# Graph attention layer, then two nucleus-attention and graph-diffusion steps

A Trainium2 kernel in Tile, and a series of changes to it. Each change is traced through the code, then its result is given.

The kernel works on 2708 nodes in 22 row tiles of up to 128 rows, first through a graph attention layer and then through two steps `s`. In each step `search` runs on one pair of tiles to find its kept attention weights, while `attended` multiplies the previous pair's weights with `va`. Alongside, `part` queues graph-diffusion work for quads of up to four tiles: PE sums `product` and `through` matmuls in the up to four PSUM tiles of `half`, and ACT copies them out. The first step writes the results through `split_rows` to `fhl_d` and `bhl_d`, which the second step reads back. Lists of closures (`fills`, `others`, `looks`, `pending`) set the order in which this work is issued under `tc.manual_schedule`, and Tile adds the waits and hands out the slots of each tag.

## The inputs

The reference program's inputs, by name, type and shape:

~~~text
x: float32 [2708, 512]
adj: float32 [2708, 2708]
L0_gnn_W: float32 [8, 512, 64]
L0_gnn_b: float32 [8, 64]
L0_gnn_a_self: float32 [8, 64]
L0_gnn_a_neigh: float32 [8, 64]
L1_gnn_W1: float32 [512, 64]
L1_gnn_W2: float32 [64, 64]
L1_gnn_W3: float32 [512, 64]
L1_gnn_U1: float32 [2, 512, 512]
L1_gnn_U2: float32 [2, 512, 512]
L1_gnn_U3: float32 [2, 512, 512]
L1_gnn_gamma: float32 [512]
L1_gnn_beta: float32 [512]
~~~

## The kernel

This version passes the check below. Parts that the changes do not touch are left out, as marked.

~~~python
import math
from contextlib import ExitStack
import concourse.bass as bass
import concourse.tile as tile
from concourse import mybir
from concourse.masks import make_identity
from concourse._compat import with_exitstack
F32 = mybir.dt.float32
BF16 = mybir.dt.bfloat16
I32 = mybir.dt.int32
U8 = mybir.dt.uint8
F32R = mybir.dt.float32r
AF = mybir.ActivationFunctionType
OP = mybir.AluOpType
AX = mybir.AxisListType
PSUM = bass.MemoryType.PSUM
DRAM = bass.MemoryType.DRAM
PE = mybir.EngineType.PE
ACT = mybir.EngineType.Activation
DVE = mybir.EngineType.DVE
SP = mybir.EngineType.SP
P = 128
LEAKY_ALPHA = 0.2
LN_EPS = 1e-5
P_NUC = 0.9
X_LO = math.exp(-4.0)
X_HI = 1.003
BISECT_STEPS = 28
GUESS = ((0.715, -0.82, 0.4), (0.711, -0.798, 0.392))
ABOUT = (0.88, 1.0, 1.12)
CURVE = 0.4
CAP = 0.06
AIM = (4.0, 8.0)
ROUNDS = (2, 4)
MORE_ROUNDS = 3
NEXT = (8, 16)
TINY = 2.0 ** -80
ROUND = 1.5 * 2.0 ** 23
# ... lines 39 to 58 left out
):
    nc = tc.nc
    N, D = x.shape
    H, _, DH = w_gat.shape
    DA = w1.shape[1]
    STEPS = u1.shape[0]
    assert D == H * DH == 512 and STEPS == 2 and DA == 64
    KD = D // P
    NT = -(-N // P)
    rows = [min(P, N - i * P) for i in range(NT)]
    cols = [slice(i * P, i * P + rows[i]) for i in range(NT)]
    NFULL = N // P
    NCH = -(-N // 512)
    CW = -(-(-(-N // NCH)) // 4) * 4
    chunks = [(c, min(c + CW, N)) for c in range(0, N, CW)]
    TG = 4
    tgroups = [list(range(g, min(g + TG, NT))) for g in range(0, NT, TG)]
    G = 2
    pairs = [list(range(g, min(g + G, NT))) for g in range(0, NT, G)]
    quads = [list(range(g, min(g + 2 * G, NT))) for g in range(0, NT, 2 * G)]
    dram = ctx.enter_context(tc.tile_pool(name="dram", bufs=1, space=DRAM))
    const = ctx.enter_context(tc.tile_pool(name="const", bufs=1))
    xb_d = dram.tile([N, D], F32, name="xb_d")
    va_d = dram.tile([N, D], F32, name="va_d")
    y_d = dram.tile([N, D], F32, name="y_d")
    kq_d = [dram.tile([P, 2, NT * P], F32, name=f"kq_d{s}") for s in range(STEPS)]
    s_d = dram.tile([NT * P, NT * P], F32, name="s_d")
    vhl_d = dram.tile([NT * P, 2, D], F32, name="vhl_d")
    fhl_d = dram.tile([NT * P, 2, D], F32, name="fhl_d")
    bhl_d = dram.tile([NT * P, 2, D], F32, name="bhl_d")
    tt_d = [dram.tile([P, KD, 2 * G * P], F32, name=f"tt_d{i}") for i in range(len(quads))]
    xa_d = dram.tile([N, D], F32, name="xa_d")
    en_d = dram.tile([H, N], F32, name="en_d")
    rank_d = dram.tile([NT * P], BF16, name="rank_d")
    ident = const.tile([P, P], F32, name="ident")
    make_identity(nc, ident)
    nhalf = const.tile([P, 1], F32, name="nhalf")
    nc.vector.memset(nhalf, -0.5)
    rsum = const.tile([P, NT], F32, name="rsum")
    csum = const.tile([P, NT], F32, name="csum")
    rinv = const.tile([P, NT], F32, name="rinv")
    cinv = const.tile([P, NT], F32, name="cinv")
    ratio = const.tile([P, NT], F32, name="ratio")
    def row_bcast(ap, n):
        return bass.AP(tensor=ap.tensor, offset=ap.offset, ap=[[0, P], [1, n]])
    def moments(pool, src, pr):
        st = pool.tile([P, 6], F32, name="ln_st")
        mv = pool.tile([P, 2], F32, name="ln_mv")
        rs = pool.tile([P, 1], F32, name="ln_rs")
        nc.vector.bn_stats(st[:pr], src)
        nc.vector.bn_aggr(mv[:pr], st[:pr])
        nc.gpsimd.tensor_scalar(rs[:pr], mv[:pr, 1:2], LN_EPS, None, op0=OP.add)
        nc.gpsimd.tensor_tensor(rs[:pr], rs[:pr], nhalf[:pr], OP.pow)
        return mv[:pr, 0:1], rs[:pr]
    def transposed(pool, psum, src, pr, name):
        pt = psum.tile([P, KD, P], F32, name="t")
        for k in range(KD):
            nc.tensor.transpose(pt[:, k, :pr], src[:pr, k * P:(k + 1) * P], ident[:pr, :pr])
        dst = pool.tile([P, KD, P], F32, name=name)
        nc.scalar.copy(dst[:, :, :pr], pt[:, :, :pr])
        return dst
    kw = const.tile([P, KD, 2 * DA], F32, name="kw")
    def project(pool, pk, v_t, t, s, bufs=None):
# ... lines 122 to 124 left out
        big = pool.tile([P, P], F32, name="kq_b", bufs=bufs)
        hl = pool.tile([P, 2, P], F32, name="kq_hl", bufs=bufs)
# ... lines 127 to 135 left out
    def split_rows(pool, eng, x, t, to):
        pr = rows[t]
        hl = pool.tile([P, 2, D], F32, name="split_hl")
        if pr < P:
            nc.gpsimd.memset(hl, 0.0)
        nc.vector.tensor_scalar(hl[:pr, 0].bitcast(I32), x.bitcast(I32), -4096, None, op0=OP.bitwise_and)
        eng.tensor_tensor(hl[:pr, 1], x, hl[:pr, 0], op=OP.subtract)
        nc.gpsimd.dma_start(out=to[t * P:(t + 1) * P], in_=hl)
    C = 1.0 - LEAKY_ALPHA
    DV = DH + 1
    HG = 4
    hgroups = [list(range(g, min(g + HG, H))) for g in range(0, H, HG)]
    NB = -(-NT // TG)
# ... lines 149 to 152 left out
    with ExitStack() as l0:
        big = l0.enter_context(tc.tile_pool(name="l0", bufs=1))
        fw = big.tile([P, NT, H, DV], F32, name="fw")
        kk = big.tile([P, NT, H], F32, name="kk")
        b_b = big.tile([P, D], F32, name="b_b")
        fsum = big.tile([P, D], F32, name="fsum")
        lone = big.tile([P, NT], F32, name="lone")
        lone_n = big.tile([P, NT], F32, name="lone_n")
        cpart = big.tile([P, NT, len(tchunks)], F32, name="cpart")
        nc.sync.dma_start(out=b_b, in_=row_bcast(b_gat, D))
        beta_b = big.tile([P, D], F32, name="beta_b")
        nc.sync.dma_start(out=beta_b, in_=row_bcast(beta, D))
        with tc.tile_pool(name="l0w", bufs=1) as wp, tc.tile_pool(name="l0p", bufs=2) as pp, \
                tc.tile_pool(name="l0ps", bufs=2, space=PSUM) as ps:
            def cleared(t):
                pr = rows[t]
                xt = pp.tile([P, D], F32, name="xt", bufs=3)
                nc.sync.dma_start(out=xt[:pr], in_=x[cols[t], :])
                h = pp.tile([P, D], F32, name="h", bufs=3)
                mean, rs = moments(pp, xt[:pr], pr)
                nc.vector.tensor_scalar(h[:pr], xt[:pr], mean, rs, op0=OP.subtract, op1=OP.mult)
                nc.gpsimd.tensor_scalar(h[:pr], h[:pr], 0.0, None, op0=OP.max)
                return h
            hts = [cleared(t) for t in range(min(2, NT))]
            w_sb = wp.tile([P, KD, D], F32, name="w_sb")
# ... lines 178 to 182 left out
            wa = wp.tile([P, KD, 2 * H], F32, name="wa")
            for i, vec in enumerate((a_self, a_neigh)):
                v_b = pp.tile([P, D], F32, name="v_b")
                nc.sync.dma_start(out=v_b, in_=row_bcast(vec, D))
                for k in range(KD):
                    prod = pp.tile([P, D], F32, name="prod")
# ... lines 189 to 193 left out
            w1_sb = wp.tile([P, KD, DA], F32, name="w1_sb")
            w2_sb = wp.tile([DA, DA], F32, name="w2_sb")
            w1_t = wp.tile([DA, KD, P], F32, name="w1_t")
            nc.sync.dma_start(out=w1_sb, in_=w1.rearrange("(k p) a -> p k a", p=P))
            nc.sync.dma_start(out=w2_sb, in_=w2)
            pw_t = ps.tile([P, KD, P], F32, name="tp")[:DA]
# ... lines 200 to 202 left out
            pw = ps.tile([P, D], F32, name="pf")[:, :KD * DA].rearrange("p (k a) -> p k a", k=KD)
# ... lines 204 to 206 left out
            hs = wp.tile([P, KD, NT], F32, name="hs")
            for t in range(NT):
                pr = rows[t]
                h = hts[t]
                pt = ps.tile([P, KD, P], F32, name="tp")
                h_t = pp.tile([P, KD, P], F32, name="h_t")
# ... lines 213 to 219 left out
                pf = ps.tile([P, D], F32, name="pf")
                pe = ps.tile([P, 2 * H], F32, name="pe")
# ... lines 222 to 229 left out
                if t % TG == 0:
                    es = pp.tile([P, TG, H], F32, name="es")
# ... lines 232 to 234 left out
                if t % TG == TG - 1 or t == NT - 1:
                    pr_t = ps.tile([TG * H, P], F32, name="pr_t")
                    nc.tensor.transpose(pr_t, es.rearrange("p t h -> p (t h)"), ident)
                    r_t = pp.tile([TG * H, P], F32, name="r_t")
# ... lines 239 to 245 left out
            hsum = wp.tile([P, KD], F32, name="hsum")
            nc.vector.tensor_reduce(hsum, hs, axis=AX.X, op=OP.add)
            psum_f = ps.tile([P, D], F32, name="pf")
            for k in range(KD):
                hsum_b = pp.tile([P, P], F32, name="hsum_b")
# ... lines 251 to 254 left out
        adjp = l0.enter_context(tc.tile_pool(name="l0adj", bufs=2))
        rbp = l0.enter_context(tc.tile_pool(name="l0r", bufs=2))
        tp = l0.enter_context(tc.tile_pool(name="l0t", bufs=10))
        work = l0.enter_context(tc.tile_pool(name="l0work", bufs=2))
        small = l0.enter_context(tc.tile_pool(name="l0small", bufs=3))
        halves = l0.enter_context(tc.tile_pool(name="l0halves", bufs=1))
        ps_o = l0.enter_context(tc.tile_pool(name="l0pso", bufs=6, space=PSUM))
        ps_t = l0.enter_context(tc.tile_pool(name="l0pst", bufs=1, space=PSUM))
        def row_sums(t):
            pr = rows[t]
            arow = adjp.tile([P, N], F32, name="arow", bufs=1)
            nc.sync.dma_start(out=arow[:pr], in_=adj[cols[t], :])
            nc.scalar.activation(arow[:pr], arow[:pr], AF.Copy, accum_out=rsum[:pr, t:t + 1])
            nc.gpsimd.tensor_scalar(lone[:pr, t:t + 1], rsum[:pr, t:t + 1], 0.0, None, op0=OP.is_equal)
            nc.gpsimd.tensor_scalar(lone_n[:pr, t:t + 1], lone[:pr, t:t + 1], float(N), None, op0=OP.mult)
        def shares(grp, n0, cw):
            r_b = rbp.tile([P, HG, 512], F32, name="r_b")
            nc.sync.dma_start(
                out=r_b[:, :len(grp), :cw],
                in_=bass.AP(tensor=en_d.tensor, offset=en_d.offset + grp[0] * N + n0,
                            ap=[[0, P], [N, len(grp)], [1, cw]]))
            return r_b
        def finished(t, o_t, c0, bank, final):
# ... lines 278 to 280 left out
            def turned():
                xt = work.tile([P, D], F32, name="xt0", bufs=3)
                nc.sync.dma_start(out=xt[:pr], in_=x[cols[t], :])
                held.append(xt)
                for g, grp in enumerate(hgroups):
                    pn = bank(g)
                    pns.append(pn[:, :HG * DV].rearrange("p (h d) -> p h d", h=HG))
                    for i, hd in enumerate(grp):
                        nc.tensor.transpose(pns[g][:pr, i, :], o_t[:, hd, c0:c0 + pr], ident[:DV, :DV])
            def shared():
                den = small.tile([P, H], F32, name="den")
                rden = small.tile([P, H], F32, name="rden")
                o = work.tile([P, D], F32, name="o", bufs=3)
# ... lines 294 to 306 left out
            def normed():
                xt, o = held
                nc.vector.scalar_tensor_tensor(o[:pr], o[:pr], 0.0, xt[:pr], op0=OP.max, op1=OP.add)
                if final:
                    nc.vector.tensor_copy(xt[:pr], o[:pr])
                held.extend(moments(small, o[:pr], pr))
                if not final:
                    with_beta(o)
            def with_beta(o):
                xt = held[0]
                nc.gpsimd.tensor_add(xt[:pr], o[:pr], beta_b[:pr])
                nc.gpsimd.dma_start(out=xb_d[cols[t], :], in_=xt[:pr])
            def cleared():
                _, o, mean, rs = held
                v = work.tile([P, D], F32, name="v", bufs=3)
                held.append(v)
                nc.vector.tensor_scalar(o[:pr], o[:pr], mean, rs, op0=OP.subtract, op1=OP.mult)
                nc.scalar.activation(v[:pr], o[:pr], AF.Relu)
                nc.gpsimd.dma_start(out=va_d[cols[t], :], in_=v[:pr])
            def asked():
                v = held[4]
                pt = bank(0).rearrange("p (k d) -> p k d", k=KD)
                for k in range(KD):
                    nc.tensor.transpose(pt[:, k, :pr], v[:pr, k * P:(k + 1) * P], ident[:pr, :pr])
                v_t = work.tile([P, KD, P], F32, name="v_t", bufs=2)
                nc.scalar.copy(v_t[:, :, :pr], pt[:, :, :pr])
                if not final:
                    split_rows(halves, nc.gpsimd, v[:pr], t, vhl_d)
                project(halves, bank(1), v_t, t, 0, bufs=TG)
            def rest():
                split_rows(halves, nc.vector, held[4][:pr], t, vhl_d)
                with_beta(held[0])
            return [turned, shared, normed, cleared, asked] + [rest] * final
        later = {}
        for ci, tiles in enumerate(tchunks):
# ... lines 342 to 345 left out
            for t in range(NT):
                pr = rows[t]
                a_c.append(adjp.tile([P, 512], F32, name="a_c", bufs=NT + 2))
                nc.sync.dma_start(out=a_c[t][:pr, :cw], in_=adj_t[cols[t], n0:n1])
                s_c = small.tile([P, 512], F32R, name="s_c", bufs=4)
# ... lines 351 to 362 left out
            o_t = work.tile([DV, H, 512], F32, name="o_t", bufs=1)
            for grp, r_b in zip(hgroups, r_bs):
                po = [ps_o.tile([P, 512], F32, name="po")[:DV] for _ in grp]
                for t in range(NT):
                    pr = rows[t]
                    for i, hd in enumerate(grp):
                        e = tp.tile([P, 512], F32, name="e")
# ... lines 370 to 378 left out
            for i, t in enumerate(tiles):
                if final:
                    bank = lambda g: ps_o.tile([P, 512], F32, name="po")
                else:
                    bank = lambda g: ps_t.tile([P, 512], F32, name=f"pn{g}")
# ... lines 384 to 400 left out
    sides = const.tile([P, 2, G], F32, name="sides")
    nc.vector.memset(sides[:, 0], 0.0)
    nc.vector.memset(sides[:, 1], 1.0)
    powers = const.tile([P, STEPS, 2, G], F32, name="powers")
# ... lines 405 to 407 left out
    about = const.tile([P, STEPS, len(ABOUT), G], F32, name="about")
# ... lines 409 to 411 left out
    weights = const.tile([P, G + 1], F32, name="weights")
    for i in range(G + 1):
        nc.vector.memset(weights[:, i:i + 1], float(1 << i))
    NA = len(ABOUT)
    down = const.tile([P, 1], F32, name="down")
    below_d = const.tile([P, P], BF16, name="below_d")
    with tc.tile_pool(name="ramps", bufs=1) as pool:
        ones = pool.tile([P, P], F32, name="ones")
        across = pool.tile([P, P], F32, name="across")
# ... lines 421 to 424 left out
    class Logits:
        def __init__(self, pools, s, grp, keys, rank):
            self.pools, self.s, self.grp, self.keys, self.rank = pools, s, grp, keys, rank
            self.p = []
        def queries(self):
            _, small, _ = self.pools
            self.q = []
            for t in self.grp:
                q = small.tile([P, 2, P], F32R, name="q_t", bufs=2 * G)
                for i in range(2):
                    nc.sync.dma_start(out=q[i * DA:(i + 1) * DA].bitcast(F32),
                                      in_=kq_d[self.s][DA:, :, t * P:(t + 1) * P])
                self.q.append(q)
        def products(self):
            wide, small, ps_l = self.pools
            for q, t in zip(self.q, self.grp):
                pr = rows[t]
                p = wide.tile([P, N], F32, name="p", bufs=4)
                for c0, c1 in chunks:
                    pl = ps_l.tile([P, 512], F32, name="t")
                    for i in range(2):
                        nc.tensor.matmul(pl[:, :c1 - c0], lhsT=q[:, i], rhs=self.keys[:, c0:c1],
                                         start=(i == 0), stop=(i == 1))
                    nc.scalar.copy(p[:pr, c0:c1], pl[:pr, :c1 - c0])
                self.p.append(p)
        def exp(self, looks=True):
# ... lines 451 to 453 left out
            self.sums = small.tile([P, 2, G], F32, name="sums")
            self.tot, self.half = self.sums[:, 0], self.sums[:, 1]
            self.pts = small.tile([P, NA, 3, G], F32, name="pts")
            self.th = small.tile([P, NA, G], F32, name="th_a")
            self.thr, self.top, self.cap = (small.tile([P, G], F32, name=n) for n in ("thr", "top", "cap"))
            self.nth = small.tile([P, NA, G], F32, name="nth", bufs=1)
            self.above = small.tile([P, NA, G], F32, name="above", bufs=1)
            self.signs = small.tile([P, NA, G], F32, name="signs", bufs=1)
# ... lines 462 to 465 left out
            nmx = small.tile([P, 2, G], F32, name="nmx1")
# ... lines 467 to 469 left out
            def over(i, func, **kw):
                pr = rows[self.grp[i]]
                junk = small.tile([P, N], U8, name="junk_a", bufs=1)
                nc.scalar.activation(junk[:pr], self.p[i][:pr], func, **kw)
            def root(i, pr):
                nc.scalar.mul(nmx[:pr, 1, i:i + 1], nmx[:pr, 0, i:i + 1], 0.5)
                over(i, AF.Exp, scale=0.5, bias=nmx[:pr, 1, i:i + 1], accum_out=self.half[:pr, i:i + 1])
            def full(i, pr):
                nc.scalar.activation(self.p[i][:pr], self.p[i][:pr], AF.Exp, bias=nmx[:pr, 0, i:i + 1],
                                     accum_out=self.tot[:pr, i:i + 1])
            def points():
                x0 = small.tile([P, 2, G], F32, name="x0")
# ... lines 482 to 492 left out
            def masses():
                gp.tensor_scalar(self.signs, self.signs, 0.5, 0.5 * N, op0=OP.mult, op1=OP.add)
                gp.tensor_tensor(self.signs, self.signs, self.th, op=OP.mult)
                gp.tensor_tensor(self.pts[:, :, 2], self.signs, self.above, op=OP.add)
# ... lines 497 to 500 left out
            if looks:
                steps.append(lambda: None)
                for i, t in enumerate(self.grp):
                    for j in range(NA):
                        for func, to in ((AF.Relu, self.above), (AF.Sign, self.signs)):
                            def look(i=i, j=j, pr=rows[t], func=func, to=to):
                                over(i, func, bias=self.nth[:pr, j, i:i + 1], accum_out=to[:pr, j, i:i + 1])
                            steps.append(look)
                steps.append(masses)
            return steps
    def search(lg, looked, early, late):
# ... lines 512 to 515 left out
        junk = wide.tile([P, -(-N // 4) * 2], F32, name="junk", bufs=1)
        junk_b = junk.bitcast(BF16)[:, :N]
        keep = [wide.tile([P, N], F32, name="keep") for _ in tiles]
        def vec(name, *shape, dtype=F32):
            return small.tile([P, *shape, G], dtype, name=name, bufs=1)
# ... lines 521 to 526 left out
        def aim(dst, th):
            v.scalar_tensor_tensor(dst, th, AIM[s], lg.cap, op0=OP.mult, op1=OP.min)
            v.scalar_tensor_tensor(dst, tot, 1.0 - P_NUC + CURVE, dst, op0=OP.mult, op1=OP.add)
            v.reciprocal(dst, dst)
        def mass(i, pr, th, dst):
            v.scalar_tensor_tensor(junk_b[:pr], ps_[i][:pr], th, ps_[i][:pr],
                                   op0=OP.is_ge, op1=OP.mult, accum_out=dst)
# ... lines 534 to 594 left out
        def choose():
            v.tensor_tensor(low, ends[:, 0, 2], thr, op=OP.is_lt)
            v.tensor_copy(kept[:, 0], ends[:, 1, 0])
            v.tensor_copy(kept[:, 1], ends[:, 1, 2])
            v.copy_predicated(kept[:, 0], low, ends[:, 0, 0])
            v.copy_predicated(kept[:, 1], low, ends[:, 0, 2])
            v.tensor_mul(th, kept[:, 0], kept[:, 0])
            v.tensor_mul(th, th, th)
        choose()
        vn = small.tile([P, G, nx], F32, name="vn", bufs=1)
        sn = small.tile([P, G, nx], F32, name="sn", bufs=1)
        left = vec("left")
        eighth = small.tile([P, G, nx // 8], F32, name="eighth", bufs=1)
        cut = vec("cut")
        den = small.tile([P, G], F32, name="den1")
# ... lines 610 to 614 left out
        flag = small.tile([P, 32], F32, name="flag", bufs=1)
        flag_t = small.tile([P, 32], F32, name="flag_t", bufs=1)
        code = small.tile([P, 1], F32, name="code", bufs=1)
        code_i = small.tile([P, 1], I32, name="code_i", bufs=1)
# ... lines 619 to 622 left out
        def kept_from(i, pr):
            v.scalar_tensor_tensor(keep[i][:pr], ps_[i][:pr], cut[:pr, i:i + 1], ps_[i][:pr],
                                   op0=OP.is_ge, op1=OP.mult, accum_out=den[:pr, i:i + 1])
        def kept_ranked(i, pr):
            v.tensor_scalar(junk_b[:pr], lg.rank[:pr], room[:pr, i:i + 1], TINY, op0=OP.is_ge, op1=OP.mult)
            v.scalar_tensor_tensor(junk_b[:pr], ps_[i][:pr], cut[:pr, i:i + 1], junk_b[:pr],
                                   op0=OP.subtract, op1=OP.is_ge)
            v.scalar_tensor_tensor(keep[i][:pr], junk_b[:pr], 1.0, ps_[i][:pr],
                                   op0=OP.mult, op1=OP.mult, accum_out=den[:pr, i:i + 1])
# ... lines 632 to 681 left out
        def finish(go):
# ... lines 683 to 694 left out
            rest = small.tile([P, G, nx], F32, name="rest", bufs=1)
# ... lines 696 to 745 left out
        def branch(go):
# ... lines 747 to 761 left out
            for arm in tc.Switch({DVE: what}, (1 << G) + 1):
                if 0 < arm < 1 << G:
                    ties([x for x in tiles if arm >> x[0] & 1])
                elif arm == 1 << G and go == 0:
                    rounds(MORE_ROUNDS)
                    choose()
                    finish(1)
                elif arm == 1 << G and go == 1:
                    v.copy_predicated(th, short, vn[:, :, nx - 1])
                    v.copy_predicated(kept[:, 1], short, den)
# ... lines 772 to 776 left out
        rden = small.tile([P, G], F32, name="rden1")
        v.reciprocal(rden, den)
        return keep, rden
    big = ctx.enter_context(tc.tile_pool(name="big", bufs=1))
    va = big.tile([P, NT, D], F32, name="va")
    keys = big.tile([P, N], F32R, name="keys")
    for s in range(STEPS):
        last = s == STEPS - 1
        with ExitStack() as st:
            wide = st.enter_context(tc.tile_pool(name=f"s{s}wide", bufs=2, reuse_waits="tile"))
            sp = st.enter_context(tc.tile_pool(name=f"s{s}sp", bufs=4 if last else 3, reuse_waits="tile"))
            work = st.enter_context(tc.tile_pool(name=f"s{s}work", bufs=2, reuse_waits="tile"))
            up = st.enter_context(tc.tile_pool(name=f"s{s}u", bufs=2, reuse_waits="tile"))
            parts = None if last else st.enter_context(tc.tile_pool(name=f"s{s}parts", bufs=2, reuse_waits="tile"))
            small = st.enter_context(tc.tile_pool(name=f"s{s}small", bufs=2, reuse_waits="tile"))
            ps_t = st.enter_context(tc.tile_pool(name=f"s{s}pst", bufs=2, space=PSUM, reuse_waits="tile"))
            ps_a = st.enter_context(tc.tile_pool(name=f"s{s}psa", bufs=2, space=PSUM, reuse_waits="tile"))
            ps_s = st.enter_context(tc.tile_pool(name=f"s{s}pss", bufs=1, space=PSUM, reuse_waits="tile"))
# ... lines 795 to 798 left out
            if last:
                also = st.enter_context(tc.tile_pool(name="s1also", bufs=1))
            rank = also.tile([P, N], BF16, name="rank") if last else None
            def values():
                for t in range(NT):
                    nc.sync.dma_start(out=va[:rows[t], t, :], in_=(xa_d if last else va_d)[cols[t], :])
            if last:
                g_b = also.tile([P, D], F32, name="g_b")
                nc.sync.dma_start(out=g_b, in_=row_bcast(gamma, D))
            def part(half, b):
                if b // 2 >= len(quads):
                    return []
                quad = quads[b // 2]
                first = b % 2 == 0
                w = len(quad) * P
                hl_d = (fhl_d if first else bhl_d) if last else vhl_d
                steps = []
                def product(c):
                    if c == 0:
                        half[:] = [ps_s.tile([P, D], F32, name=f"q{i}") for i in range(len(quad) if last else KD)]
                        if last and first:
                            across_t.append(work.tile([P, KD, 2 * G * P], F32, name="tt", bufs=1))
                            nc.sync.dma_start(out=across_t[-1][:, :, :w], in_=tt_d[b // 2][:, :, :w])
                    hl = sp.tile([P, 2, D], F32R, name="hl", bufs=3)
                    nc.sync.dma_start(out=hl.bitcast(F32), in_=hl_d[c * P:(c + 1) * P])
                    s_r = sp.tile([P, 2 * G * P], F32R, name="s_r")
                    nc.sync.dma_start(out=s_r[:, :w].bitcast(F32),
                                      in_=s_d[c * P:(c + 1) * P, quad[0] * P:quad[0] * P + w])
                    for j in range(len(half)):
                        for h in range(2):
                            if last:
                                nc.tensor.matmul(half[j], lhsT=s_r[:, j * P:(j + 1) * P], rhs=hl[:, h],
                                                 start=(c == 0 and h == 0), stop=(c == NT - 1 and h == 1))
                            else:
                                nc.tensor.matmul(half[j][:, :w], lhsT=hl[:, h, j * P:(j + 1) * P], rhs=s_r[:, :w],
                                                 start=(c == 0 and h == 0), stop=(c == NT - 1 and h == 1))
                def across():
                    tt = work.tile([P, KD, 2 * G * P], F32, name="tt", bufs=1)
                    for k in range(KD):
                        nc.scalar.copy(tt[:, k, :w], half[k][:, :w])
                    nc.gpsimd.dma_start(out=tt_d[b // 2][:, :, :w], in_=tt[:, :, :w])
                    across_t.append(tt)
                def through(u, k, start):
                    if start and k == 0:
                        half[:] = [ps_s.tile([P, D], F32, name=f"q{i}") for i in range(len(quad))]
                    u_k = up.tile([P, D], F32, name="u_k", bufs=4 if last else 3)
                    nc.sync.dma_start(out=u_k, in_=u[k * P:(k + 1) * P, :])
                    for j in range(len(quad)):
                        nc.tensor.matmul(half[j], lhsT=across_t[-1][:, k, j * P:(j + 1) * P], rhs=u_k,
                                         start=(start and k == 0), stop=(start and k == KD - 1))
                def scaled(inv, to, now):
                    paced(pending, len(pending))
                    for j, t in enumerate(quad):
                        pr = rows[t]
                        x = work.tile([P, D], F32, name="xe", bufs=4)
                        nc.scalar.activation(x[:pr], half[j][:pr], AF.Copy, scale=inv[:pr, t:t + 1])
                        pending.append(lambda x=x, t=t, pr=pr: split_rows(parts, nc.vector, x[:pr], t, to))
                    if now:
                        paced(pending, len(pending))
                def summed(j, inv):
                    t = quad[j]
                    pr = rows[t]
                    if first:
                        z = work.tile([P, D], F32, name="z", bufs=6)
                        nc.sync.dma_start(out=z[:pr], in_=y_d[cols[t], :])
                        spread_z[t] = z
                    x = work.tile([P, D], F32, name="xe", bufs=2)
                    nc.scalar.activation(x[:pr], half[j][:pr], AF.Copy, scale=inv[:pr, t:t + 1])
                    z = spread_z[t]
                    nc.gpsimd.tensor_tensor(z[:pr], z[:pr], x[:pr], op=OP.add)
                js = range(len(quad))
                if last:
                    u, inv = (u1[0], rinv) if first else (u2[0], cinv)
                    for c in range(NT):
                        k = KD - 1 - (NT - 1 - c) // 3
                        if k >= 0 and (NT - 1 - c) % 3 == 0:
                            steps.append(lambda k=k: through(u, k, False))
                        steps.append(lambda c=c: product(c))
                    steps += [lambda j=j: summed(j, inv) for j in js]
                    return steps
                if first:
                    return [lambda c=c: product(c) for c in range(NT)]
                steps.append(across)
                for u, inv, to, now in ((u1[1], rinv, fhl_d, b > 1), (u2[1], cinv, bhl_d, False)):
                    steps += [lambda k=k, u=u: through(u, k, True) for k in range(KD)]
                    steps.append(lambda inv=inv, to=to, now=now: scaled(inv, to, now))
                return steps
            across_t = []
            pending = []
            spread_z = {}
            def paced(steps, n):
                for step in steps[:n]:
                    step()
                del steps[:n]
            def attended(grp, keep, rden, fills, others, first=3):
                def turned(i, t, cs):
                    pr = rows[t]
                    pt = ps_t.tile([P, TG, P], F32, name="t")
                    at = work.tile([P, TG, P], F32, name="at")
                    for j, c in enumerate(cs):
                        nc.tensor.transpose(pt[:rows[c], j, :pr], keep[i][:pr, cols[c]], ident[:pr, :pr])
                    full = sum(rows[c] == P for c in cs)
                    for r, j0, j1 in ((P, 0, full), (rows[cs[-1]], full, len(cs))):
                        if j0 < j1:
                            nc.scalar.copy(at[:r, j0:j1, :pr], pt[:r, j0:j1, :pr])
                    return at
                steps = [(i, t, cs) for i, t in enumerate(grp) for cs in tgroups]
                at = turned(*steps[0])
                out_ = []
                for n, (i, t, cs) in enumerate(steps):
                    pr = rows[t]
                    nxt = turned(*steps[n + 1]) if n + 1 < len(steps) else None
                    if n >= first:
                        paced(fills, 1 + i if last else 1 if n > 8 else 2)
                    if cs[0] == 0:
                        pa = ps_a.tile([P, D], F32, name="a")
                    for j, c in enumerate(cs):
                        nc.tensor.matmul(pa[:pr], lhsT=at[:rows[c], j, :pr], rhs=va[:rows[c], c, :],
                                         start=(c == 0), stop=(c == NT - 1))
                    if not last or i or len(grp) == 1:
                        paced(others, 1)
                    if not last and i and cs[0] == TG:
                        out_[0] = transposed(up, ps_t, out_[0], rows[grp[0]], "v_t")
                    if cs[-1] == NT - 1:
                        x = work.tile([P, D], F32, name="yo" if last else "xa")
                        nc.scalar.activation(x[:pr], pa[:pr], AF.Copy, scale=rden[:pr, i:i + 1])
                        if last:
                            nc.gpsimd.tensor_tensor(x[:pr], x[:pr], spread_z.pop(t)[:pr], op=OP.add)
                        out_.append(x)
                    at = nxt
                    yield
                return out_
            def rest_of(work_):
                while True:
                    try:
                        next(work_)
                    except StopIteration as done_:
                        return done_.value
            def mixed(grp, xa, others, fills, final=False):
                if not final:
                    paced(others, 2)
                v_t = [xa[0] if len(grp) > 1 else transposed(up, ps_t, xa[0], rows[grp[0]], "v_t")]
                v_t += [transposed(up, ps_t, xa[i], rows[grp[i]], "v_t") for i in range(1, len(grp))]
                if final:
                    for i, t in enumerate(grp):
                        project(small, ps_t.tile([P, 512], F32, name="t"), v_t[i], t, s + 1)
                for n in (1, 0):
                    pz = [ps_a.tile([P, D], F32, name="a") for _ in grp]
                    for k in range(KD):
                        u_k = up.tile([P, D], F32, name="u_k", bufs=3)
# ... lines 949 to 954 left out
                    for i, t in enumerate(grp):
                        pr = rows[t]
                        y = work.tile([P, D], F32, name="yo", bufs=4)
# ... lines 958 to 961 left out
                    if n and not final:
                        for i, t in enumerate(grp):
                            project(small, ps_t.tile([P, 512], F32, name="t"), v_t[i], t, s + 1)
            def normed(t, y):
                pr = rows[t]
                mean, rs = moments(small, y[:pr], pr)
                xb = work.tile([P, D], F32, name="xw", bufs=2)
                nc.sync.dma_start(out=xb[:pr], in_=xb_d[cols[t], :])
                def rest():
                    nc.vector.scalar_tensor_tensor(y[:pr], y[:pr], mean, g_b[:pr], op0=OP.subtract, op1=OP.mult)
                    nc.vector.scalar_tensor_tensor(y[:pr], y[:pr], rs, xb[:pr], op0=OP.mult, op1=OP.add)
                    nc.gpsimd.dma_start(out=out[cols[t], :], in_=y[:pr])
                return rest
            def ranks():
                same = wide.tile([P, N], F32, name="keep")
                mask = wide.tile([P, N], F32, name="keep").bitcast(BF16)[:, :(NT + 1) * P]
                junk = wide.tile([P, -(-N // 4) * 2], F32, name="junk", bufs=1).bitcast(BF16)[:, :N]
                own = small.tile([P, NT], F32, name="own", bufs=1)
                rk = small.tile([P, NT], F32, name="rk", bufs=1)
                ramp = sp.tile([P, 2 * G * P], F32R, name="s_r")[:, :P]
# ... lines 982 to 984 left out
                for c0, c1 in chunks:
                    pl = ps_t.tile([P, 512], F32, name="t")
                    nc.tensor.matmul(pl[:, :c1 - c0], lhsT=ramp, rhs=keys[:, c0:c1], start=True, stop=True)
                    nc.scalar.copy(same[:, c0:c1], pl[:, :c1 - c0])
                for cs in tgroups:
                    pt = ps_t.tile([P, TG, P], F32, name="t")
                    for j, c in enumerate(cs):
                        nc.tensor.transpose(pt[:rows[c], j], same[:, cols[c]], ident)
                    full = [c for c in cs if rows[c] == P]
                    for r, c0, c1 in ((P, cs[0], cs[0] + len(full)), (rows[cs[-1]], cs[0] + len(full), cs[-1] + 1)):
                        if c0 < c1:
                            nc.scalar.copy(own[:r, c0:c1], pt[:r, c0 - cs[0]:c1 - cs[0], 0])
                def counted(ts):
                    for t in ts:
                        pr = rows[t]
                        w = t * P + pr
                        o = (NT - t) * P
                        nc.vector.scalar_tensor_tensor(junk[:pr, :w], same[:pr, :w], own[:pr, t:t + 1],
                                                       mask[:pr, o:o + w], op0=OP.is_equal, op1=OP.mult,
                                                       accum_out=rk[:pr, t:t + 1])
                def spread():
                    pt = ps_t.tile([P, TG, P], F32, name="t")
                    nc.tensor.transpose(pt[:NT, 0], rk, ident)
                    rk_t = small.tile([NT, P], BF16, name="rk_t", bufs=1)
                    nc.scalar.copy(rk_t, pt[:NT, 0])
                    nc.sync.dma_start(out=rank_d.rearrange("(t p) -> t p", p=P), in_=rk_t)
                    nc.sync.dma_start(out=rank, in_=row_bcast(rank_d, N))
                nc.vector.memset(rk, 0.0)
                counted(range(NT // 2))
                return lambda: counted(range(NT // 2, NT)), spread
            pools = (wide, small, ps_t)
            NP = len(pairs)
            with tc.manual_schedule(engines={PE, ACT, DVE, SP}):
                counted, spread = ranks() if last else (None, None)
                lg = [Logits(pools, s, grp, keys, rank) for grp in pairs[:1]]
                lg[0].queries()
                lg[0].products()
                steps = lg[0].exp(looks=False)
                if last:
                    counted()
                for step in steps:
                    step()
                half = []
                lg += [Logits(pools, s, grp, keys, rank) for grp in pairs[1:2]]
                lg[1].queries()
                for step in part(half, 0):
                    step()
                values()
                done = []
                ready = None
                looks = []
                for g in range(-1, NP):
                    fills = []
                    others = part(half, g + 2)
                    if g + 2 < NP:
                        lg[g + 2].products()
                    if g + 3 < NP:
                        lg.append(Logits(pools, s, pairs[g + 3], keys, rank))
                        lg[g + 3].queries()
                    norms = [normed(t, y) for t, y in done] if last else []
                    done = []
                    if g >= 0:
                        final = g == NP - 1 and not last
                        att = attended(pairs[g], *ready, fills, others, 3 if g else len(tgroups) + 1)
                    if g == 0:
                        while looks:
                            next(att)
                            paced(looks, 2)
                    def early(g=g):
                        if g + 2 < NP:
                            fills.extend(lg[g + 2].exp())
                        return lambda: [rest() for rest in norms] + [paced(pending, len(pending))]
                    def late(g=g):
                        if g >= 0:
                            out_ = rest_of(att)
                            if last:
                                done.extend(zip(pairs[g], out_))
                            else:
                                mixed(pairs[g], out_, others, fills, final)
                            while others or fills:
                                paced(others, 2)
                                paced(fills, 1)
                            return
                        if last:
                            spread()
                        if last:
                            paced(fills, 5 + G * NA)
                            paced(others, len(others))
                        else:
                            paced(others, 1)
                            paced(fills, 2 * G + 1)
                            while others:
                                paced(others, KD + 1)
                                paced(fills, G)
                        looks.extend(fills)
                    if g + 1 < NP:
                        ready = search(lg[g + 1], g >= 0, early, late)
                    else:
                        for rest in norms:
                            rest()
                        paced(pending, len(pending))
                        late()
                if last:
                    for rest in [normed(t, y) for t, y in done]:
                        rest()
_INS = ['x', 'adj', 'adj_t', 'L0_gnn_W', 'L0_gnn_b', 'L0_gnn_a_self', 'L0_gnn_a_neigh',
        'L1_gnn_W1', 'L1_gnn_W2', 'L1_gnn_W3', 'L1_gnn_U1', 'L1_gnn_U2', 'L1_gnn_U3',
        'L1_gnn_gamma', 'L1_gnn_beta']
_OUTS = [((2708, 512), 'float32')]
def kernel(**inputs):
# ... lines 1095 to 1098 left out
    from concourse.bass_utils import run_bass_kernel_spmd as _run
    nc = _bacc.Bacc("TRN2", target_bir_lowering=False, num_devices=1)
    arrays, args = {}, []
    for name in _INS:
        a = _np.asarray(inputs['adj']).T if name == 'adj_t' else inputs[name]
        a = _np.ascontiguousarray(a)
        arrays[f"in_{name}_dram"] = a
        args.append(nc.dram_tensor(f"in_{name}_dram", a.shape, _mybir.dt.from_np(a.dtype), kind="ExternalInput").ap())
    for i, (shape, dtype) in enumerate(_OUTS):
        dt = _mybir.dt.from_np(_np.dtype(dtype))
        args.append(nc.dram_tensor(f"out_{i}_dram", shape, dt, kind="ExternalOutput").ap())
    with _tile.TileContext(nc) as tc:
        kernel_body(tc, *args)
    r = _run(nc, [arrays], core_ids=[0])
    got = tuple(r.results[0][f"out_{i}_dram"] for i in range(len(_OUTS)))
    return got[0]
~~~

## The check

Each version is built for the chip and then run in the instruction-level simulator with its race detector on. The run must end, and the outputs must be finite and agree with the reference within bounds. A version can fail by a data race (a PSUM bank conflict among them), a semaphore race, a deadlock, NaN or inf, wrong values, a read of memory that it has not written, or a refusal by the build. The simulator fills memory that was never written with NaN and refuses most reads of bytes that still belong to an earlier tile. Tile gives a tile its slot at its first write; tiles of one tag take their slots in the order in which the code first writes them, while other ready work may be reordered; a deadlock over slots is found when the kernel is built.

## Change 1, to the kernel above

~~~diff
--- before.py
+++ after.py
@@ -828,7 +828,7 @@
                         for h in range(2):
                             if last:
                                 nc.tensor.matmul(half[j], lhsT=s_r[:, j * P:(j + 1) * P], rhs=hl[:, h],
-                                                 start=(c == 0 and h == 0), stop=(c == NT - 1 and h == 1))
+                                                 start=(c == 0 and h == 0), stop=False)
                             else:
                                 nc.tensor.matmul(half[j][:, :w], lhsT=hl[:, h, j * P:(j + 1) * P], rhs=s_r[:, :w],
                                                  start=(c == 0 and h == 0), stop=(c == NT - 1 and h == 1))
@@ -845,9 +845,8 @@
                     nc.sync.dma_start(out=u_k, in_=u[k * P:(k + 1) * P, :])
                     for j in range(len(quad)):
                         nc.tensor.matmul(half[j], lhsT=across_t[-1][:, k, j * P:(j + 1) * P], rhs=u_k,
-                                         start=(start and k == 0), stop=(start and k == KD - 1))
+                                         start=(start and k == 0), stop=(k == KD - 1))
                 def scaled(inv, to, now):
-                    paced(pending, len(pending))
                     for j, t in enumerate(quad):
                         pr = rows[t]
                         x = work.tile([P, D], F32, name="xe", bufs=4)
@@ -869,17 +868,14 @@
                 js = range(len(quad))
                 if last:
                     u, inv = (u1[0], rinv) if first else (u2[0], cinv)
-                    for c in range(NT):
-                        k = KD - 1 - (NT - 1 - c) // 3
-                        if k >= 0 and (NT - 1 - c) % 3 == 0:
-                            steps.append(lambda k=k: through(u, k, False))
-                        steps.append(lambda c=c: product(c))
+                    steps += [lambda c=c: product(c) for c in range(NT)]
+                    steps += [lambda k=k: through(u, k, False) for k in range(KD)]
                     steps += [lambda j=j: summed(j, inv) for j in js]
                     return steps
                 if first:
                     return [lambda c=c: product(c) for c in range(NT)]
                 steps.append(across)
-                for u, inv, to, now in ((u1[1], rinv, fhl_d, b > 1), (u2[1], cinv, bhl_d, False)):
+                for u, inv, to, now in ((u1[1], rinv, fhl_d, True), (u2[1], cinv, bhl_d, False)):
                     steps += [lambda k=k, u=u: through(u, k, True) for k in range(KD)]
                     steps.append(lambda inv=inv, to=to, now=now: scaled(inv, to, now))
                 return steps
@@ -1067,22 +1063,14 @@
                             return
                         if last:
                             spread()
-                        if last:
-                            paced(fills, 5 + G * NA)
-                            paced(others, len(others))
-                        else:
-                            paced(others, 1)
-                            paced(fills, 2 * G + 1)
-                            while others:
-                                paced(others, KD + 1)
-                                paced(fills, G)
+                        paced(fills, 5 + G * NA)
+                        paced(others, len(others))
                         looks.extend(fills)
                     if g + 1 < NP:
                         ready = search(lg[g + 1], g >= 0, early, late)
                     else:
                         for rest in norms:
                             rest()
-                        paced(pending, len(pending))
                         late()
                 if last:
                     for rest in [normed(t, y) for t, y in done]:
~~~

The change runs the last step's `through` matmuls after all `product` steps with `stop` on the final one, flushes `pending` after every `rinv` `scaled`, drops its flushes on entering `scaled` and before the final `late()`, and unifies pacing. Two things are to be checked: whether every closure in `pending` runs before `bhl_d` is read, and whether `split_rows` reads each `xe` tile before its slot is needed again.

In the first step `scaled` for `cinv` gets `now` False, so its closures stay in `pending`. Quad 5 holds tiles 20 and 21. Its odd part is made at `g` = 9 and issued by `late`: `rest_of(att)` has 12 rounds with `paced(others, 1)` for 11 steps. The last step appends two closures.

The flush left for `cinv` is in the callable that `early` returns. The kernel's `else` branch, which replaces a search at `g` = 10, spelled out that callable's body, `rest()` and the flush, and then `late()`; so the callable of `g` = 9 precedes the append. The branch now has no flush, `part(half, 12)` is empty, and the second step sets `pending = []`. Nothing writes `bhl_d` for tiles 20 and 21. There `product(20)` of part 1 loads 128 rows of NaN.

The `xe` slots hold. `rinv` closures are flushed at once, and a quad's four `cinv` closures leave through the callable of the next even `g`, before another `scaled`.

Verdict: it produces NaN or inf.

Result: the version produced NaN or inf.

~~~text
NonfiniteError: bhl_d_68 has 131072 nan elements, 100%
~~~

## Change 2, to the kernel above

~~~diff
--- before.py
+++ after.py
@@ -828,7 +828,7 @@
                         for h in range(2):
                             if last:
                                 nc.tensor.matmul(half[j], lhsT=s_r[:, j * P:(j + 1) * P], rhs=hl[:, h],
-                                                 start=(c == 0 and h == 0), stop=(c == NT - 1 and h == 1))
+                                                 start=(c == 0 and h == 0), stop=False)
                             else:
                                 nc.tensor.matmul(half[j][:, :w], lhsT=hl[:, h, j * P:(j + 1) * P], rhs=s_r[:, :w],
                                                  start=(c == 0 and h == 0), stop=(c == NT - 1 and h == 1))
@@ -845,9 +845,8 @@
                     nc.sync.dma_start(out=u_k, in_=u[k * P:(k + 1) * P, :])
                     for j in range(len(quad)):
                         nc.tensor.matmul(half[j], lhsT=across_t[-1][:, k, j * P:(j + 1) * P], rhs=u_k,
-                                         start=(start and k == 0), stop=(start and k == KD - 1))
+                                         start=(start and k == 0), stop=(k == KD - 1))
                 def scaled(inv, to, now):
-                    paced(pending, len(pending))
                     for j, t in enumerate(quad):
                         pr = rows[t]
                         x = work.tile([P, D], F32, name="xe", bufs=4)
@@ -869,17 +868,14 @@
                 js = range(len(quad))
                 if last:
                     u, inv = (u1[0], rinv) if first else (u2[0], cinv)
-                    for c in range(NT):
-                        k = KD - 1 - (NT - 1 - c) // 3
-                        if k >= 0 and (NT - 1 - c) % 3 == 0:
-                            steps.append(lambda k=k: through(u, k, False))
-                        steps.append(lambda c=c: product(c))
+                    steps += [lambda c=c: product(c) for c in range(NT)]
+                    steps += [lambda k=k: through(u, k, False) for k in range(KD)]
                     steps += [lambda j=j: summed(j, inv) for j in js]
                     return steps
                 if first:
                     return [lambda c=c: product(c) for c in range(NT)]
                 steps.append(across)
-                for u, inv, to, now in ((u1[1], rinv, fhl_d, b > 1), (u2[1], cinv, bhl_d, False)):
+                for u, inv, to, now in ((u1[1], rinv, fhl_d, True), (u2[1], cinv, bhl_d, False)):
                     steps += [lambda k=k, u=u: through(u, k, True) for k in range(KD)]
                     steps.append(lambda inv=inv, to=to, now=now: scaled(inv, to, now))
                 return steps
~~~

The change places the last step's `through` matmuls after all `product` steps, moves `stop` to the final `through`, and replaces the flush of `pending` on entering `scaled` with one after every `rinv` call. Two things are to be checked: whether `half[j]` holds the complete sum when `summed` reads it, and whether `pending` holds no unread `xe` tile whenever `scaled` starts writing new ones.

Each `half[j]` is a `[P, D]` F32 tile, 2 KiB a partition, one whole PSUM bank. In the last step `product` issues 22 × 2 = 44 matmuls into it, and only `c == 0 and h == 0` starts. All carry `stop=False`, so the group is open when four `through` matmuls follow with `start` False; `k == KD - 1` closes it after 48. The Trainium skill's PSUM page says that a matmul without the first flag adds where the bit is set. `summed` stands behind these in `steps`, so its copy reads the whole sum. In the first step `start` is True for `through`, and `stop` keeps its value.

In `scaled` tag `xe` has four slots and a quad at most four tiles. `rinv` flushes before its call returns, so for their slots the `cinv` activations wait only on DVE reads issued earlier. Odd parts run at `g` = -1, 1, ..., 9; in the even round between, `search` runs `early`'s callable, which also stores `out` in the last step, and it empties `pending`. The `else` branch flushes the final two closures.

Verdict: it passes the check.

Result: the version passed the check.

## Change 3, on top of change 2

~~~diff
--- before.py
+++ after.py
@@ -846,14 +846,12 @@
                     for j in range(len(quad)):
                         nc.tensor.matmul(half[j], lhsT=across_t[-1][:, k, j * P:(j + 1) * P], rhs=u_k,
                                          start=(start and k == 0), stop=(k == KD - 1))
-                def scaled(inv, to, now):
-                    for j, t in enumerate(quad):
-                        pr = rows[t]
-                        x = work.tile([P, D], F32, name="xe", bufs=4)
-                        nc.scalar.activation(x[:pr], half[j][:pr], AF.Copy, scale=inv[:pr, t:t + 1])
-                        pending.append(lambda x=x, t=t, pr=pr: split_rows(parts, nc.vector, x[:pr], t, to))
-                    if now:
-                        paced(pending, len(pending))
+                def scaled(j, inv, to):
+                    t = quad[j]
+                    pr = rows[t]
+                    x = work.tile([P, D], F32, name="xe", bufs=4)
+                    nc.scalar.activation(x[:pr], half[j][:pr], AF.Copy, scale=inv[:pr, t:t + 1])
+                    split_rows(parts, nc.vector, x[:pr], t, to)
                 def summed(j, inv):
                     t = quad[j]
                     pr = rows[t]
@@ -872,15 +870,15 @@
                     steps += [lambda k=k: through(u, k, False) for k in range(KD)]
                     steps += [lambda j=j: summed(j, inv) for j in js]
                     return steps
-                if first:
-                    return [lambda c=c: product(c) for c in range(NT)]
-                steps.append(across)
-                for u, inv, to, now in ((u1[1], rinv, fhl_d, True), (u2[1], cinv, bhl_d, False)):
-                    steps += [lambda k=k, u=u: through(u, k, True) for k in range(KD)]
-                    steps.append(lambda inv=inv, to=to, now=now: scaled(inv, to, now))
+                cut = NT - NT // 5
+                steps += [lambda c=c: product(c) for c in (range(cut) if first else range(cut, NT))]
+                if not first:
+                    steps.append(across)
+                    for u, inv, to in ((u1[1], rinv, fhl_d), (u2[1], cinv, bhl_d)):
+                        steps += [lambda k=k, u=u: through(u, k, True) for k in range(KD)]
+                        steps += [lambda j=j, inv=inv, to=to: scaled(j, inv, to) for j in js]
                 return steps
             across_t = []
-            pending = []
             spread_z = {}
             def paced(steps, n):
                 for step in steps[:n]:
@@ -1028,10 +1026,13 @@
                 values()
                 done = []
                 ready = None
-                looks = []
+                looks, left = [], []
                 for g in range(-1, NP):
                     fills = []
-                    others = part(half, g + 2)
+                    held = len(left)
+                    paced(left, held // 2)
+                    others = left + part(half, g + 2)
+                    left = []
                     if g + 2 < NP:
                         lg[g + 2].products()
                     if g + 3 < NP:
@@ -1049,7 +1050,7 @@
                     def early(g=g):
                         if g + 2 < NP:
                             fills.extend(lg[g + 2].exp())
-                        return lambda: [rest() for rest in norms] + [paced(pending, len(pending))]
+                        return lambda: [rest() for rest in norms]
                     def late(g=g):
                         if g >= 0:
                             out_ = rest_of(att)
@@ -1063,22 +1064,15 @@
                             return
                         if last:
                             spread()
-                        if last:
-                            paced(fills, 5 + G * NA)
-                            paced(others, len(others))
-                        else:
-                            paced(others, 1)
-                            paced(fills, 2 * G + 1)
-                            while others:
-                                paced(others, KD + 1)
-                                paced(fills, G)
+                        paced(fills, 5 + G * NA)
+                        paced(others, len(others) if last else NT // 5 + 1 + KD)
                         looks.extend(fills)
+                        left.extend(others)
                     if g + 1 < NP:
                         ready = search(lg[g + 1], g >= 0, early, late)
                     else:
                         for rest in norms:
                             rest()
-                        paced(pending, len(pending))
                         late()
                 if last:
                     for rest in [normed(t, y) for t, y in done]:
~~~

The change makes `scaled` handle one tile and split it at once without `pending`, divides the first step's products between both parts of a quad, and carries unfinished steps over in `left`. Two things are to be checked: whether steps carried in `left` finish with `half` and `across_t[-1]` before the next quad replaces them, and whether `half` accumulates every `c` exactly once before `across`.

In the first step an odd part has 21 steps for a full quad: products 18 to 21, `across`, four `through`, four `scaled`, four `through`, four `scaled`. At `g` = -1 `late` paces `NT // 5 + 1 + KD` = 9 and puts 12 in `left`. At `g` = 0 six run at once, and six head `others = left + part(half, g + 2)`. `paced` takes from the front, so they precede quad 1's `product(0)`, which replaces `half`. The next `across` belongs to part 3 at `g` = 1, after `late` has emptied `others`. Later rounds return before `left.extend(others)`, and the last step paces everything.

`cut` is 22 - 4 = 18, so the even part issues `c` = 0 to 17 and the odd part 18 to 21. Of the products only `c == 0` refills `half` and starts the group; `c` = 21 stops it. Each even part is drained before the odd part is made, and no other `q` tile comes between. `scaled` issues `split_rows` directly, so a fifth `xe` write waits on DVE reads issued four calls earlier.

Verdict: it passes the check.

Result: the version passed the check.

## Change 4, to the kernel above

~~~diff
--- before.py
+++ after.py
@@ -1067,15 +1067,8 @@
                             return
                         if last:
                             spread()
-                        if last:
-                            paced(fills, 5 + G * NA)
-                            paced(others, len(others))
-                        else:
-                            paced(others, 1)
-                            paced(fills, 2 * G + 1)
-                            while others:
-                                paced(others, KD + 1)
-                                paced(fills, G)
+                        paced(fills, 5 + G * NA)
+                        paced(others, len(others))
                         looks.extend(fills)
                     if g + 1 < NP:
                         ready = search(lg[g + 1], g >= 0, early, late)
~~~

The change gives both steps one pacing in `late` when `g` is -1: `5 + G * NA` entries of `fills`, then all of `others`, with the remainder going to `looks`. Two things are to be checked: whether the remaining `looks` finish before `search` uses their results and before `att` is exhausted, and whether back-to-back `scaled` calls release their `xe` and `half` slots in time.

In the first step `others` holds 11 steps at `g` = -1. The replaced code paced 5 entries of `fills`, then 2 after each of two groups of five steps, 9 in all. Now `5 + G * NA` = 11 are issued, so `looks` receives two entries fewer. At `g` = 0 each `next(att)` is followed by two entries, so the loop draws one round fewer than in the kernel, out of the 12 that `att` has. `while looks` empties the list before `search(lg[1], ...)` is called, so every sum is issued ahead of its readers. The last step's counts are unchanged.

`scaled` still opens with `paced(pending, len(pending))`. In part 1 `rinv` fills the four `xe` slots and appends four closures; the `cinv` call issues their DVE reads before its first activation. The tags `q0` to `q3` have one slot each. The `through` at `k` = 0 for `u2` waits on the `rinv` copies, issued one step earlier, and the `through` for `u1` waits on `across`. Each wait points back in the code, so no circle closes.

Verdict: it passes the check.

Result: the version passed the check.
